# A change to a kernel

A Trainium2 kernel in raw Bass. Each change is traced through the code before it is run; then its result is given, and at the end why.

## The inputs

From the reference program:

~~~python
kernel_name = 'mk_flamingo_gated_d2_seqx_r4_7e93fa'
~~~

The reference program's inputs, by name, type and shape:

~~~text
x: float32 [4, 1024, 256]
ctx_1024: float32 [4, 154, 256]
g_xattn: float32 [2]
g_ffn: float32 [2]
L0_xattn_Wq: float32 [256, 256]
L0_xattn_bq: float32 [256]
L0_xattn_Wk: float32 [256, 256]
L0_xattn_bk: float32 [256]
L0_xattn_Wv: float32 [256, 256]
L0_xattn_bv: float32 [256]
L0_xattn_Wo: float32 [256, 256]
L0_xattn_bo: float32 [256]
L0_ffn_gate_w: float32 [256, 64]
L0_ffn_shared_gate_w: float32 [256, 1]
L0_ffn_shared_gate_up_w: float32 [256, 1024]
L0_ffn_shared_down_w: float32 [512, 256]
L0_ffn_expert_gate_up_w: float32 [64, 256, 256]
L0_ffn_expert_down_w: float32 [64, 128, 256]
L1_ffn_W_exp: float32 [256, 1024]
L1_ffn_b_exp: float32 [1024]
L1_ffn_up_weights: float32 [10, 512, 2, 2]
L1_ffn_up_bias: float32 [1024]
L1_ffn_down_weights: float32 [10, 512, 2, 2]
L1_ffn_W_con: float32 [1024, 256]
L1_ffn_b_con: float32 [256]
L1_ffn_down_bias: float32 [256]
~~~

## The kernel

This version passes the check below. Parts that the changes do not touch are left out, as marked.

~~~python
from collections import deque
from contextlib import ExitStack
import numpy as np
import concourse.bass as bass
from concourse import mybir
F32 = mybir.dt.float32
F32R = mybir.dt.float32r
BF16 = mybir.dt.bfloat16
F16 = mybir.dt.float16
I32 = mybir.dt.int32
U32 = mybir.dt.uint32
ALU = mybir.AluOpType
ACT = mybir.ActivationFunctionType
AX = mybir.AxisListType
P = 128
# ... lines 16 to 19 left out
HD = DIM // HEADS
# ... lines 21 to 24 left out
HALF = 512
HT = HALF // P
HALVES = TOKENS // HALF
CD = DIM // P
STACK = 96
NK = HEADS + PAIRS
EXPERTS, TOPK, CAP = 64, 8, 128
INNER, SHARED = 128, 512
SK = SHARED // P
HID = 1024
# ... lines 35 to 40 stand in the diff
SUMS = 2
BURST = 4
NB = 16
NA = CAP // NB
EG = P // NA
ROWS1 = STACK + 4
FAR = 4096.0
# ... lines 48 to 55 left out
BEHIND = 4
# ... lines 57 to 60 left out
class Ring:
    def __init__(self, aps, full=None, free=None):
        self.aps, self.full, self.free, self.turn = list(aps), full, free, {}
    def book(self, key, count=1):
        for i in range(count):
            self.turn[key, i] = len(self.turn)
    def place(self, key, i=0):
        return self.turn[key, i] % len(self.aps)
    def lap(self, key, i=0):
        return self.turn[key, i] // len(self.aps)
    def ap(self, key, i=0):
        return self.aps[self.place(key, i)]
    def vacant(self, key, i=0):
        return self.free[self.place(key, i)], self.lap(key, i)
    def filled(self, key, i=0):
        return self.full[self.place(key, i)], self.lap(key, i) + 1
    def freed(self, key, i=0):
        return self.free[self.place(key, i)], self.lap(key, i) + 1
    def fills(self, key, i=0):
        return self.full[self.place(key, i)]
    def frees(self, key, i=0):
        return self.free[self.place(key, i)]
# ... lines 83 to 85 left out
    def up(self):
        self.n += 1
        return 1
class Stream:
    def __init__(self, plan):
        self.plan, self.steps = plan, deque()
    def add(self, name, steps):
        self.steps.extend((name, s) for s in steps)
        return name
    def step(self, n=1):
        for _ in range(n):
            if self.steps:
                self.plan.extend(self.steps.popleft()[1])
# ... lines 99 to 120 left out
def plan_first():
# ... lines 122 to 156 left out
                late.add("after", after_steps(q // GROUPS))
        after = sets[i + 2] if i + 2 < len(sets) else []
# ... lines 159 to 171 left out
    back = Stream(plan)
    back.add(("shared", 0), shared_steps(0)[:SHARED_EARLY])
    for i in range(TAIL_TILES):
        late.step()
        plan += [("hots", i + AHEAD), ("place", i)]
        if i in SHARED_AT:
            back.step()
    late.drain()
    back.drain()
    return plan
def shared_steps(h):
    steps = [[("sh_weights",), ("sh_split", 0)]] if h == 0 else []
    steps.append([("sh_up", h, 0)])
    steps += [[("sh_inner", h, k), ("sh_up", h, k + 1)] for k in range(SK - 1)]
    steps.append([("sh_inner", h, SK - 1)])
    if h + 1 < HALVES:
        steps[-4].append(("sh_load", h + 1))
        steps[-1].append(("sh_split", h + 1))
    return steps + [[("sh_down", h, two)] for two in range(HT // 2)]
# ... lines 191 to 206 stand in the diff
    return steps
def plan_experts():
    plan = [("load_expert", e) for e in range(3)]
    back, fusing = Stream(plan), Stream(plan)
    for h in range(HALVES - LATE):
        back.add(("shared", h), shared_steps(h)[0 if h else SHARED_EARLY:])
    fusing.add("fuse", fuse_steps())
    for i in range(TAIL_TILES, TILES):
        if i + AHEAD < TILES:
            plan.append(("hots", i + AHEAD))
        plan.append(("place", i))
        back.step()
    plan.append(("lists",))
# ... lines 220 to 226 stand in the diff
                plan.append((work, n - lag))
            if work == "gate_up":
# ... lines 229 to 235 stand in the diff
    back.drain()
    return plan
def norm_units(kind, h):
    return [("stats", kind, h), ("rstd", kind, h), ("norm", kind, h)]
PEAKS_FROM, PEAKS_AT = 4, (1, 1, 1, 1, 4, 1, 1, 1, 1, 4)
WEIGHTS_FROM = 8
BURST_AT = (8, 13)
def burst(h, b, peak):
    up = [("up", h, BURST * b + k) for k in range(BURST)]
# ... lines 245 to 247 left out
def beside(h, c):
    units, peak = [], []
    if h + 1 < HALVES:
        at = c - PEAKS_FROM
        if 0 <= at < len(PEAKS_AT):
            peak = [("peak", h + 1, t, two) for t in range(HT) for two in range(PAIRS // 2)]
            peak = peak[sum(PEAKS_AT[:at]):sum(PEAKS_AT[:at + 1])]
# ... lines 255 to 284 left out
        for b, at in enumerate(BURST_AT):
# ... lines 286 to 290 left out
def plan_last():
# ... lines 292 to 314 left out
    for n in range(20 * (HALVES + 1)):
# ... lines 316 to 327 left out
        if h == 0:
            assert c < WEIGHTS_FROM or not late.steps
            if WEIGHTS_FROM <= c < WEIGHTS_FROM + 4:
                plan.append(("split_up", 2 * (c - WEIGHTS_FROM)))
            elif c in (WEIGHTS_FROM + 4, WEIGHTS_FROM + 5):
                plan.append(("split_con", 4 * (c - WEIGHTS_FROM - 4)))
            if c == WEIGHTS_FROM + 1:
                plan += [("clear_v1", 1), ("load_v1", 1)]
        plan += beside(h, c)
    return plan
MISC = {"keys": 1, "values": 1, "turn_q": CD, "project_q": 1, "normalize": 1, "turn_att": CD,
# ... lines 339 to 345 stand in the diff
            ring.book(unit, counts[unit[0]])
def build(nc, D, out):
    ctx = ExitStack()
    with ctx:
        sem = lambda name: ctx.enter_context(nc.semaphore(name))
        sems = lambda name, n: [sem(f"{name}{i}") for i in range(n)]
        def sb(name, shape, dt, scope=ctx):
            return scope.enter_context(nc.sbuf_tensor(name, list(shape), dt))
        psum = ctx.enter_context(nc.psum_tensor("psum", [P, 8, 512], F32))
        bank = [psum[:, i, :] for i in range(8)]
        score_bank, o_bank, o_bank1, out_bank = bank[0:5], bank[5], bank[2], bank[3:5]
        first, experts, last = plan_first(), plan_experts(), plan_last()
        norm_no = {u[1:]: i for i, u in enumerate(v for v in first + last if v[0] == "stats")}
        misc = Ring(bank[6:8], sems("misc_full", 2), sems("misc_free", 2))
        for plan in (first, experts):
            book(misc, plan, MISC)
        fused = Ring(bank[4:6], sems("fused_full", 2), sems("fused_free", 2))
        book(fused, experts, FUSING)
# ... lines 364 to 439 left out
        with ExitStack() as scope:
            s1 = lambda n, s, d: sb(n, s, d, scope)
# ... lines 442 to 448 left out
            sh_inner = s1("shared_inner", [P, 2, SK, HALF], F32R)
            a_iota = s1("a_iota", [P, 4, NA, EG], BF16)
            b_iota = s1("b_iota", [P, NB, EXPERTS], BF16)
            lane_no = s1("lane_no", [P, 1], F32)
            spare_row = s1("spare_row", [P, 1], F32)
            diag = s1("diag", [P, NB, EG], F32)
            spare_at = s1("spare_at", [P, 1], F32)
            numbers = s1("token_numbers", [P, 2, NB], F32)
            hot_a = [s1(f"hot_a{i}", [P, 4, NA, EG], BF16) for i in range(HOTS)]
            numbered = [s1(f"numbered{i}", [P, 4, NA, EG], F16) for i in range(HOTS)]
            hot_b = [s1(f"hot_b{i}", [P, NB, EXPERTS], BF16) for i in range(HOTS)]
            lists = s1("lists", [P, 4, NB, EG], F32)
            lists_b = s1("lists_b", [P, 4, NB], F32)
            by_expert = s1("by_expert", [EXPERTS, P], F32)
            tokens = s1("tokens", [P, EXPERTS], U32)
            sum_rows = s1("sum_rows", [P, EXPERTS], U32)
            listed = s1("listed", [P, 3, EXPERTS], F32)
            expert_w = [s1(f"expert_w{i}", [P, 3, DIM], F32) for i in range(8)]
            got = [s1(f"got{i}", [P, ROW], F32) for i in range(6)]
            got_t = [s1(f"got_t{i}", [P, CD, P], F32) for i in range(3)]
            silu = [s1(f"silu{i}", [P, P], F32) for i in range(2)]
            inner = [s1(f"inner{i}", [P, P], F32) for i in range(3)]
            made = [s1(f"made{i}", [P, DIM], F32) for i in range(4)]
            bf_u = s1("butterfly_u", [P, HB, DIM + 1], F32)
# ... lines 473 to 478 stand in the diff
            own_part = [s1(f"stage_p{i}", [P, P], F32) for i in range(2)]
            sgu_staged, sd_staged = staging[:, 0:CD * 2 * SHARED], staging[:, CD * 2 * SHARED:CD * 2 * SHARED + SK * DIM]
        with ExitStack() as scope:
            s2 = lambda n, s, d: sb(n, s, d, scope)
            up_hi = s2("w_up_high", [P, CD, HID], F32R)
            con_hi = s2("w_con_high", [P, HB, DIM], F32R)
            feats = s2("feats3", [P, 2, CD, HALF], F32R)
# ... lines 486 to 503 left out
        stage_over = sem("stage_over")
        x_in, ident_in, gates_in, wq_in, bk_in = sems("x_in", HALVES), sem("ident_in"), sem("gates_in"), sem("wq_in"), sem("bk_in")
        wv_in, bo_in, wo_in, gate_w_in, upper_in = (sem(f"{n}_in") for n in ("wv", "bo", "wo", "gate_w", "upper"))
        ctx_in, wk_in, wk_laid, k_in, q_in = sem("ctx_in"), sem("wk_in"), sem("wk_laid"), *(
            [sems(f"{n}_in{i}_", 4) for i in range(2)] for n in "kq")
        rows_out, feats_out, sums_clear = sem("rows_out"), sem("feats_out"), sem("sums_clear")
        hot_in, lane_in, diag_in, sgu_in, exp_in, fuse_in, b_con_in = (
            sem(n) for n in ("hot_in", "lane_in", "diag_in", "sgu_in", "exp_in", "fuse_in", "b_con_in"))
        sh_in, sd_in, con_in, expert_in = sem("sh_in"), sem("sd_in"), sem("con_in"), sems("expert_in", 8)
        list_out, list_in, gathered, scattered = sem("list_out"), sem("list_in"), sems("gathered", 6), sems("scattered", SUMS)
        k1_in, v1_in, fetched_in = sems("k1_in", 2), sems("v1_in", 2), sems("fetched_in", SUMS)
        max_in, out_done = sems("max_in", 2), sem("out_done")
        pool_set, ln_var, ln_rstd, x_added, out_biased, hid_split = (
            sem(n) for n in ("pool_set", "ln_var", "ln_rstd", "x_added", "out_biased", "hid_split"))
        dve_own, ln_bn, ln_stats, ln_normed, bias_set = (
            sem(n) for n in ("dve_own", "ln_bn", "ln_stats", "ln_normed", "bias_set"))
        keys_split, queries_split, weighted, masked, rows_set, summed = (
# ... lines 521 to 528 stand in the diff
            sem(n) for n in ("tanh_done", "keys_rounded", "queries_rounded", "clipped", "logged", "exped", "kept", "gate_exped"))
        feats_set, hot_a_set, got_turned, silu_set, sh_silu_set, sh_rounded, part_set, across_own = (
            sem(n) for n in ("feats_set", "hot_a_set", "got_turned", "silu_set", "sh_silu_set", "sh_rounded", "part_set", "across_own"))
        peak_rounded, feats_rounded, w_rounded = (sem(n) for n in ("peak_rounded", "feats_rounded", "w_rounded"))
        scored, weighed, placed, turned_got, gated, downed, out_made = (
            sem(n) for n in ("scored", "weighed", "placed", "turned_got", "gated", "downed", "out_made"))
        FIRST = len(CHUNKS)
# ... lines 536 to 540 left out
        def send(engine, stage, stack, landed, parts=((0, 0), (0, 32), (1, 64))):
# ... lines 542 to 551 left out
        def tensor_program(T):
            def turn(kind, ring, key, src):
                for c in range(CD):
# ... lines 555 to 561 left out
                    m.then_inc(ring.fills(key, c), 1)
            def project_keys(b):
# ... lines 564 to 573 left out
                m.then_inc(misc.fills(key), 1)
            def project_values(b):
# ... lines 576 to 584 left out
                m.then_inc(misc.fills(key), 1)
# ... lines 586 to 600 left out
            def attention_scores(n, base, size, free, q_stacks, k_stacks, row, head_at, rest_at):
                h, g, j = CHUNKS[n]
                q, k, to = q_stacks[h % len(q_stacks)], k_stacks[h // 2 % 2], score_bank[n % size]
# ... lines 604 to 657 left out
            def project_o(h, two):
# ... lines 659 to 672 left out
                m.then_inc(misc.fills(key), 1)
            def turn_rows(h):
                turn(("r", h), misc, ("turn_rows", h), rows)
            def gate(h):
# ... lines 677 to 679 left out
                T.wait_ge(*misc.freed(("turn_rows", h), CD - 1))
# ... lines 681 to 685 left out
                m.then_inc(misc.fills(key), 1)
            def count(h):
# ... lines 688 to 701 left out
                m.then_inc(misc.fills(key), 1)
            def sh_up(h, k):
                key = ("sh_up", h, k)
                if k == 0:
                    T.wait_ge(sh_split, 4 + h if h else 3)
                for half in range(2):
                    if shared_banks(h).lap(key, half):
                        T.wait_ge(*shared_banks(h).vacant(key, half))
                    for n, (pw, pf) in enumerate(PRODUCTS):
# ... lines 711 to 715 left out
                    m.then_inc(shared_banks(h).fills(key, half), 1)
            def sh_down(h, two):
                key = ("sh_down", h, two)
                if two == 0:
                    T.wait_ge(sh_inner_set, SK * (h + 1))
                    if h == 0:
                        T.wait_ge(sh_split, 4)
                T.wait_ge(*shared_banks(h).vacant(key))
                for i in range(2):
                    t = 2 * two + i
                    for k in range(SK):
                        for n, (pi, pw) in enumerate(PRODUCTS):
                            m = T.matmul(shared_banks(h).ap(key)[:, i * DIM:(i + 1) * DIM], sh_inner[:, pi, k, t * P:(t + 1) * P],
# ... lines 729 to 736 stand in the diff
                    T.wait_ge(*fused.freed(("inside", n - HB)))
                elif which:
                    if k == 0:
                        T.wait_ge(across_set, 6 * HB)
                elif k == 0:
                    T.wait_ge(exp_in, 16)
                    T.wait_ge(tokens_set, 1)
                if fused.lap(key):
                    T.wait_ge(*fused.vacant(key))
                T.matmul(fused.ap(key)[:, 0:width], matrix[n % 4][:, :], buf[:, k, 0:width], start=True,
                         stop=True).then_inc(fused.fills(key), 1)
            def turn_up(n):
                key, c, q = ("turn_up", n), n // 2, n % 2
                if n == 0:
                    T.wait_ge(across_set, 3 * HB)
                T.wait_ge(*fused.vacant(key))
                for i in range(4):
                    m = T.transpose(fused.ap(key)[:, i * P:(i + 1) * P], bf_v[:, 4 * q + i, c * P:(c + 1) * P], ident[:, :])
                m.then_inc(fused.fills(key), 1)
            def place(i):
# ... lines 757 to 764 left out
            def list_tokens():
                T.wait_ge(list_in, 64)
                T.transpose(bank[4][:, 0:EXPERTS], by_expert[:, :], ident[0:EXPERTS, 0:EXPERTS]).then_inc(placed, 1)
# ... lines 768 to 785 left out
            def down(e):
# ... lines 787 to 793 left out
            def peak(h, t, two):
# ... lines 795 to 800 left out
                for i in range(2):
# ... lines 802 to 808 left out
                    T.matmul(view[:, :, P:KEYS], q[0:STACK, p, t * P:(t + 1) * P], rest[:, 2 * i:2 * i + 2, 0:REST],
                             start=True, stop=True).then_inc(wide.fills(key, i), 1)
            def turn_peaks(h):
                key = ("peaks", h)
                T.wait_ge(*wide.freed(("peak", h, HT - 1, PAIRS // 2 - 1), 1))
# ... lines 814 to 816 left out
                m.then_inc(wide.fills(key), 1)
# ... lines 818 to 833 left out
            def normalize1(h, g):
# ... lines 835 to 839 left out
                m.then_inc(wide.fills(key), 1)
            def turn_f(h):
                turn(("f", h), wide, ("turn_f", h), normed1)
            def up(h, k):
                key = ("up", h, k)
                if k == 0:
                    for c in range(CD):
                        T.wait_ge(*wide.freed(("turn_f", h), c))
                if h == 0 and k % 2 == 0:
                    T.wait_ge(con_split, k // 2 + 1)
                T.wait_ge(*wide.vacant(key))
                for i, (pw, pf) in enumerate(PRODUCTS):
                    for c in range(CD):
                        m = T.matmul(wide.ap(key), up_parts[pw][:, c, k * P:(k + 1) * P], feats[:, pf, c, :],
                                     start=i == 0 and c == 0, stop=i == 2 and c == CD - 1)
                m.then_inc(wide.fills(key), 1)
            def out_part(h, b, k):
# ... lines 857 to 860 left out
                for t in range(HT):
                    if n == 0 and t % 2 == 0:
                        T.wait_ge(*late.freed(("sh_down", HALVES - 1, t // 2)))
                    if k == 0 and t % 2 == 0 and n:
                        T.wait_ge(out_added, n // BURST * 2 - 1 + t // 2)
                    for q, (ph, pw) in enumerate(PRODUCTS):
                        m = T.matmul(out_bank[t // 2][:, t % 2 * DIM:(t % 2 + 1) * DIM],
                                     hidden[k][:, ph, t * P:(t + 1) * P], con_parts[pw][:, BURST * b + k, :],
                                     start=k == 0 and q == 0 and t % 2 == 0,
                                     stop=k == BURST - 1 and q == 2 and t % 2 == 1)
                m.then_inc(out_made, 1)
# ... lines 872 to 878 stand in the diff
            for n, plan in enumerate((first, experts, last)):
                if n:
                    T.drain().then_inc(stage_over, 1)
                    T.wait_ge(stage_over, 5 * n)
                for name, *of in plan:
                    if name in units:
                        units[name](*of)
        def scalar_program(A):
            def evacuate(ring, key, dst, i=0):
                A.wait_ge(*ring.filled(key, i))
# ... lines 889 to 894 left out
            def key_round(b):
                if b:
                    wait_all(A, k_in[(b - 1) % 2], (b - 1) // 2 + 1)
                A.wait_ge(*misc.freed(("keys", b)))
# ... lines 899 to 904 left out
            def q_feats_(h):
                if h:
                    A.wait_ge(*misc.filled(("project_q", h - 1, CD - 1)))
                for c in range(CD):
                    evacuate(misc, ("turn_q", h), q_feats[:, c, :], c).then_inc(misc.frees(("turn_q", h), c), 1)
            def clip(n):
# ... lines 911 to 913 left out
                A.activation(weights[n % 9][:, :], score_bank[n % 5], ACT.Relu, scale=-1.0).then_inc(clipped, 1)
# ... lines 915 to 917 left out
            def exp(n):
                A.wait_ge(logged, n + 1)
                A.activation(weights[n % 9][:, :], weights[n % 9][:, :], ACT.Exp, scale=-1.0).then_inc(exped, 1)
            def keep(group):
                h, g = group // GROUPS, group % GROUPS
                if g == 0 and h >= 2:
                    A.wait_ge(*misc.filled(("normalize", h - 2, HT - 1)))
                A.wait_ge(weighed, 2 * group + 2)
                A.activation(turned[h % 2][:, g, :], o_bank, ACT.Copy).then_inc(kept, 1)
            def att_feats(h):
                if h:
                    A.wait_ge(*misc.filled(("gate", h - 1)))
                    A.wait_ge(feats_out, 16 * h)
                for c in range(CD):
                    evacuate(misc, ("turn_att", h), row_feats[:, c, :], c).then_inc(misc.frees(("turn_att", h), c), 1)
            def row_feats_(h):
                A.wait_ge(*misc.filled(("project_o", h, 1)))
                for c in range(CD):
                    evacuate(misc, ("turn_rows", h), row_feats[:, c, :], c).then_inc(misc.frees(("turn_rows", h), c), 1)
            def gate_exp(h):
                A.wait_ge(*misc.freed(("gate", h)))
                A.activation(probs[:, :, :], probs[:, :, :], ACT.Exp)
                A.activation(small[h % 2][:, 1, :], small[h % 2][:, 1, :], ACT.Exp, scale=-1.0).then_inc(gate_exped, 1)
# ... lines 941 to 945 left out
            def sh_split_(h):
                if h:
                    A.wait_ge(*shared_banks(h - 1).filled(("sh_up", h - 1, SK - 1), 1))
# ... lines 949 to 953 left out
            def sh_up(h, k):
                n, key = SK * h + k, ("sh_up", h, k)
                if n >= 3:
                    A.wait_ge(sh_inner_set, n - 2)
                A.wait_ge(*shared_banks(h).filled(key, 0))
                A.activation(sh_silu[n % 3][:, :], shared_banks(h).ap(key, 0), ACT.Silu).then_inc(shared_banks(h).frees(key, 0), 1)
            def sh_inner_(h, k):
                n = SK * h + k
                if h and k == 0:
                    A.wait_ge(*shared_banks(h - 1).filled(("sh_down", h - 1, 1)))
# ... lines 964 to 986 stand in the diff
                elif k == 0:
                    A.wait_ge(across_set, HB * n)
                A.activation(dst[:, k, 0:width], src[:, k, 0:width], ACT.Copy,
                             scale=taps[:, 2 * which, s, k:k + 1]).then_inc(across_own, 1)
            def turn_up(n):
                key, c, q = ("turn_up", n), n // 2, n % 2
                A.wait_ge(*fused.filled(key))
                A.activation(w_up[:, c, 4 * q * P:4 * (q + 1) * P], fused.ap(key), ACT.Copy).then_inc(fused.frees(key), 1)
            def hots(i):
# ... lines 996 to 998 left out
                A.activation(numbered[i % HOTS][:, :, :, :], hot_a[i % HOTS][:, :, :, :], ACT.Copy,
                             scale=numbers[:, i // NB, i % NB:i % NB + 1]).then_inc(hot_a_set, 1)
# ... lines 1001 to 1023 left out
            def turn_peaks(h):
                if h:
                    A.wait_ge(max_in[(h - 1) % 2], 64 * ((h - 1) // 2 + 1))
                A.wait_ge(*wide.filled(("peaks", h)))
                A.activation(peak_t[:, 0, :], wide.ap(("peaks", h))[0:HEADS, :], ACT.Copy,
                             scale=-1.0).then_inc(peak_rounded, 1)
# ... lines 1030 to 1034 left out
            def weigh1(group, part):
                if part:
                    if group >= 2:
                        A.wait_ge(*wide.filled(("normalize1", (group - 2) // GROUPS, (group - 2) % GROUPS)))
                    A.wait_ge(weighed, 2 * KEPT1 + 2 * group + 2)
                    A.activation(turned1[group % 2][:, :], o_bank1, ACT.Copy).then_inc(kept, 1)
            def split_up(q):
                cols = slice(q * P, (q + 2) * P)
                if q == 0:
                    A.wait_ge(*late.freed(("sh_down", HALVES - 1, 1)))
# ... lines 1045 to 1052 left out
            def up(h, k):
                n, key = HB * h + k, ("up", h, k)
                if n >= 2:
                    A.wait_ge(hid_split, n - 1)
                A.wait_ge(*wide.filled(key))
                A.activation(whole[n % 2][:, :], wide.ap(key), ACT.Gelu,
                             bias=hid_bias[:, k:k + 1]).then_inc(wide.frees(key), 1)
# ... lines 1060 to 1082 left out
        def vector_program(V):
# ... lines 1084 to 1105 left out
            def norm(kind, h):
                n = norm_no[kind, h]
                if kind == "q":
                    to = normed
                    if h:
                        V.wait_ge(*misc.filled(("turn_q", h - 1), CD - 1))
                elif kind == "r":
                    to = rows
# ... lines 1114 to 1116 left out
                else:
                    to = normed1
# ... lines 1119 to 1170 left out
            def set_values(b):
                key, to, by = ("values", b), values[b % 2], lambda v: v.rearrange("p (h d) -> p h d", d=HD)
# ... lines 1173 to 1272 left out
            def position(h):
                key = ("count", h)
                counts = misc.ap(key)[:, 0:HT * EXPERTS].rearrange("p (t n) -> p t n", n=EXPERTS)
                V.wait_ge(*misc.filled(key))
                V.scalar_tensor_tensor(picked[:, :, :], masks[:, :, :], -FAR, counts, ALU.mult,
                                       ALU.add).then_inc(misc.frees(key), 1)
                V.wait_ge(*misc.freed(key))
# ... lines 1280 to 1291 left out
            def sh_weights():
                for n in range(2):
                    part = slice(n * 2 * SHARED, (n + 1) * 2 * SHARED)
                    V.wait_ge(sh_rounded, n + 1)
                    V.tensor_tensor(w_sgu[:, 1, part], sgu_staged[:, part], w_sgu[:, 0, part].bitcast(F32),
                                    ALU.subtract).then_inc(sh_split, 1)
            def sh_split_(h):
                V.wait_ge(sh_rounded, 3 if h == 0 else SH_ROUNDED(h, 0))
                V.tensor_tensor(sh_parts[:, 1], sh_feats[:, :], sh_parts[:, 0].bitcast(F32),
                                ALU.subtract).then_inc(sh_split, 1)
                if h == 0:
                    V.wait_ge(sh_rounded, 4)
                    V.tensor_tensor(w_sd[:, 1], sd_staged, w_sd[:, 0].bitcast(F32),
                                    ALU.subtract).then_inc(sh_split, 1)
            def sh_up(h, k):
                n, key = SK * h + k, ("sh_up", h, k)
                V.wait_ge(*shared_banks(h).freed(key, 0))
                V.wait_ge(*shared_banks(h).filled(key, 1))
                V.tensor_tensor(sh_silu[n % 3][:, :], sh_silu[n % 3][:, :], shared_banks(h).ap(key, 1),
                                ALU.mult).then_inc(shared_banks(h).frees(key, 1), 1)
            def sh_inner_(h, k):
                n = SK * h + k
                V.wait_ge(sh_rounded, SH_ROUNDED(h, k + 1))
                V.tensor_tensor(sh_inner[:, 1, k, :], sh_silu[n % 3][:, :], sh_inner[:, 0, k, :].bitcast(F32),
                                ALU.subtract).then_inc(sh_inner_set, 1)
            def sh_down(h, two):
                key = ("sh_down", h, two)
                V.wait_ge(*shared_banks(h).filled(key))
                for i in range(2):
                    t = HT * h + 2 * two + i
# ... lines 1322 to 1337 stand in the diff
                at = o if which else k
                V.wait_ge(across_own, HB * n + k + 1)
                V.scalar_tensor_tensor(dst[:, k, 0:width], src[:, o, 0:width], taps[:, 2 * which + 1, s, at:at + 1],
                                       dst[:, k, 0:width], ALU.mult, ALU.add).then_inc(across_set, 1)
            def set_hid_bias():
                V.wait_ge(across_set, 3 * HB)
                V.tensor_tensor(hid_bias[:, :], bf_v[:, :, DIM], up_bias[:, :], ALU.add)
            def set_out_bias():
# ... lines 1346 to 1348 left out
                V.tensor_scalar(b_out[:, :], b_out[:, :], tg[:, 3:4], None, ALU.mult)
            def hots(i):
                if i == 0:
                    V.wait_ge(hot_in, 32)
                    V.wait_ge(lane_in, 16)
                    V.scalar_tensor_tensor(numbers[:, 1, :], b_iota[:, :, 0], float(P), lane_no[:, 0:1].to_broadcast([P, NB]),
                                           ALU.mult, ALU.add).then_inc(dve_own, own.up())
# ... lines 1356 to 1374 left out
            def set_tokens():
# ... lines 1376 to 1385 left out
                V.scalar_tensor_tensor(listed[:, 0, :], listed[:, 1, :], spare_at[:, 0:1], listed[:, 2, :],
                                       ALU.mult, ALU.add).then_inc(dve_own, own.up())
                V.wait_ge(dve_own, own.n)
                V.tensor_copy(sum_rows[:, :], listed[:, 0, :]).then_inc(tokens_set, 1)
            def gate_up(e):
# ... lines 1391 to 1393 left out
                V.tensor_tensor(inner[e % 3][:, :], silu[e % 2][:, :], bank[2][:, P:2 * P],
                                ALU.mult).then_inc(inner_set, 1)
            def down(e):
# ... lines 1397 to 1418 left out
            def peak(h, t, two):
                key = ("peak", h, t, two)
                for i in range(2):
                    p = 2 * two + i
                    view = wide.ap(key, i)[:, 0:2 * KEYS].rearrange("p (a k) -> p a k", a=2)
                    V.wait_ge(*wide.filled(key, i))
                    V.tensor_reduce(peaks[h % 2][:, t, 2 * p:2 * p + 2], view, AX.X,
                                    ALU.max).then_inc(wide.frees(key, i), 1)
            def turn_peaks(h):
                key = ("peaks", h)
                V.wait_ge(peak_rounded, h + 1)
                V.scalar_tensor_tensor(peak_t[:, 1, :], wide.ap(key)[0:HEADS, :], -1.0, peak_t[:, 0, :].bitcast(F32),
                                       ALU.mult, ALU.subtract).then_inc(wide.frees(key), 1)
            def normalize1(h, g):
                key, to = ("normalize1", h, g), att1[g % 2]
# ... lines 1434 to 1436 left out
                V.wait_ge(*wide.filled(key))
                V.reciprocal(s, view[:, :, :, HD]).then_inc(dve_own, own.up())
                V.wait_ge(dve_own, own.n)
                V.tensor_tensor(to[:, :, :].rearrange("p t (j d) -> p t j d", d=HD), view[:, :, :, 0:HD],
                                s.unsqueeze(3).to_broadcast([P, HT, 4, HD]), ALU.mult).then_inc(wide.frees(key), 1)
                V.wait_ge(*wide.freed(key))
# ... lines 1443 to 1454 left out
            def turn_f(h):
                key = ("turn_f", h)
                for c in range(CD):
                    V.wait_ge(feats_rounded, CD * h + c + 1)
                    V.tensor_tensor(feats[:, 1, c, :], wide.ap(key, c), feats[:, 0, c, :].bitcast(F32),
                                    ALU.subtract).then_inc(wide.frees(key, c), 1)
            def up(h, k):
                n, b = HB * h + k, (2 * h + k // BURST) - 1
                if b >= 0:
                    V.wait_ge(out_made, BURST * b + k % BURST + 1)
                V.wait_ge(*wide.freed(("up", h, k)))
                V.tensor_copy(hidden[k % BURST][:, 0, :], whole[n % 2][:, :]).then_inc(hid_cast, 1)
            def out_add(h, b, k):
                if k == BURST - 1:
# ... lines 1469 to 1472 left out
                    for two in range(HT // 2):
                        xs = x[:, HT * h + 2 * two:HT * h + 2 * two + 2, :].rearrange("p i f -> p (i f)")
                        if b:
                            V.wait_ge(out_added, 2 * n - 1 + two)
                        V.scalar_tensor_tensor(xs, out_bank[two], tg[:, 3:4], xs, ALU.mult,
                                               ALU.add).then_inc(out_added, 1)
            set_masks()
            units = {"stats": stats_, "norm": norm, "key_mask": key_mask, "bias_parts": set_bias_parts, "key_rest": key_rest,
# ... lines 1481 to 1487 stand in the diff
                     "normalize1": normalize1, "split_up": split_up, "split_con": split_con,
                     "turn_f": turn_f, "up": up, "out": out_add}
            for n, plan in enumerate((first, experts, last)):
                if n:
                    V.drain().then_inc(stage_over, 1)
                    V.wait_ge(stage_over, 5 * n)
                for name, *of in plan:
                    if name in units:
                        units[name](*of)
        def gpsimd_program(G):
# ... lines 1498 to 1516 left out
            def gather(e):
                if e == 0:
                    G.wait_ge(tokens_set, 1)
# ... lines 1520 to 1531 left out
            def clear_v1(i):
                G.wait_ge(*late.freed(("sh_down", HALVES - 1, 1)))
                clear_values(values1[i:i + 1])
            def add_experts(h, i):
                if h:
                    G.wait_ge(fetched_in[i], 16 * (h + 1))
                    if h >= HALVES - LATE:
                        G.wait_ge(*late.freed(("sh_down", h, 1)))
# ... lines 1540 to 1575 left out
        def sync_program(S):
# ... lines 1577 to 1582 left out
            def load_wk():
                for g in range(GROUPS):
                    to = wk_by_group[:, g, :, :].rearrange("p c (s a d) -> p (c s) a d", a=2, d=HD)
# ... lines 1586 to 1660 left out
            def load_v1(b):
# ... lines 1662 to 1665 left out
                src, to = D["ctx"][b], values1[b % 2]
# ... lines 1667 to 1722 left out
        def _(_):
            tensor_program(nc.tensor)
        @block.scalar
        def _(_):
            scalar_program(nc.scalar)
        @block.vector
        def _(_):
            vector_program(nc.vector)
        @block.gpsimd
        def _(_):
            gpsimd_program(nc.gpsimd)
        @block.sync
        def _(_):
# ... lines 1736 to 1771 left out
def tap_rows(w):
    own, other = np.empty((STAGES, HID), w.dtype), np.empty((STAGES, HID), w.dtype)
# ... lines 1774 to 1780 left out
def laid_out(i):
# ... lines 1782 to 1807 left out
    taps = np.empty((4, STAGES, HID), i["L1_ffn_up_weights"].dtype)
    taps[0], taps[1] = tap_rows(i["L1_ffn_up_weights"])
    taps[2], taps[3] = tap_rows(i["L1_ffn_down_weights"])
    at = np.arange(HID)
    for s in range(INSIDE):
        taps[1, s] = taps[1, s][at ^ (1 << s)]
# ... lines 1814 to 1830 left out
~~~

## The check

Each version is built for the chip and then run in the instruction-level simulator with its race detector on. The run must end, and the outputs must be finite and agree with the reference within bounds. A version can fail by a data race, a semaphore race, a deadlock, NaN or inf, wrong values, a read of memory that it has not written, or a refusal by the build. The simulator fills memory that was never written with NaN and refuses most reads of bytes that still belong to an earlier tile.

## Change 1, to the kernel above

~~~diff
--- before.py
+++ after.py
@@ -35,6 +35,9 @@
 HB = HID // P
 STAGES = 10
 INSIDE = 7
+TOGETHER = (((0, 1), (2, 3), (4, 5), (6,)), ((6,), (5, 4), (3, 2), (1, 0)))
+ROUNDS = len(TOGETHER[0])
+MOVED = [(which, i) for which in range(2) for i in range(ROUNDS) if len(TOGETHER[which][i]) == 2]
 EPS = 1e-5
 ROW = DIM + EXPERTS
 NL = EXPERTS + 1
@@ -191,16 +194,16 @@
 def fuse_steps():
     steps = []
     for which in range(2):
-        first = which * INSIDE * HB
-        inside = [[("matrix", first), ("matrix", first + 1)]] + [[] for _ in range(INSIDE * HB - 1)]
-        for n in range(INSIDE * HB):
-            if n + 2 < INSIDE * HB:
+        first = which * ROUNDS * HB
+        inside = [[("matrix", first), ("matrix", first + 1)]] + [[] for _ in range(ROUNDS * HB - 1)]
+        for n in range(ROUNDS * HB):
+            if n + 2 < ROUNDS * HB:
                 inside[n].append(("matrix", first + n + 2))
             inside[n].append(("inside", first + n))
         across = [[("across", 3 * which + i, k) for k in range(q, q + 2)] for i in range(STAGES - INSIDE)
                   for q in range(0, HB, 2)]
         if which == 0:
-            steps += inside + across + [[("turn_up", n)] for n in range(2 * CD)]
+            steps += [[("taps",)], []] + inside + across + [[("turn_up", n)] for n in range(2 * CD)]
             steps += [[("hid_bias",)]] + [[] for _ in range(4)]
         else:
             steps += across + inside + [[("out_bias",)]]
@@ -220,7 +223,7 @@
     back.step(3)
     plan.append(("tokens",))
     stages = (("down", 5), ("gate_up", 4), ("turn", 3), ("gather", 0))
-    share = len(back.steps) - BEHIND
+    share, fuses, slot = len(back.steps) - BEHIND, len(fusing.steps), 0
     for n in range(EXPERTS + 5):
         for work, lag in stages:
             if 0 <= n - lag < EXPERTS:
@@ -229,7 +232,9 @@
                 if n * share // EXPERTS != (n + 1) * share // EXPERTS and len(back.steps) > BEHIND:
                     back.step()
             elif work != "gather":
-                fusing.step(1 + (n % 8 == 0 and work == "down"))
+                if slot * fuses // (2 * EXPERTS) != (slot + 1) * fuses // (2 * EXPERTS):
+                    fusing.step()
+                slot += 1
         if n + 3 < EXPERTS:
             plan.append(("load_expert", n + 3))
     fusing.drain()
@@ -339,7 +344,7 @@
         "project_o": 1, "turn_rows": CD, "gate": 1, "count": 1, "sh_up": 2, "sh_down": 1}
 SHARED_LATE = {"sh_up": 2, "sh_down": 1}
 WIDE = {"turn_q1": CD, "peak": 2, "peaks": 1, "normalize1": 1, "turn_f": CD, "up": 1}
-FUSING = {"inside": 1, "turn_up": 1}
+FUSING = {"taps": 1, "inside": 1, "turn_up": 1}
 def book(ring, plan, counts):
     for unit in plan:
         if unit[0] in counts:
@@ -473,6 +478,8 @@
             bf_v = s1("butterfly_v", [P, HB, DIM + 1], F32)
             swaps = s1("swaps", [P, INSIDE, P], F32)
             taps = s1("taps", [P, 4, STAGES, HB], F32)
+            coef = s1("coef", [P, 2, ROUNDS, 4, HB], F32)
+            both_swaps = s1("both_swaps", [P, INSIDE // 2, P], F32)
             up_bias = s1("up_bias", [P, HB], F32)
             down_bias = s1("down_bias", [P, DIM], F32)
             matrix = [s1(f"stage_m{i}", [P, P], F32) for i in range(4)]
@@ -521,8 +528,8 @@
             sem(n) for n in ("keys_split", "queries_split", "weighted", "masked", "rows_set", "summed"))
         hot_b_set, hot_a_seen, listed_set, tokens_set, inner_set, made_set = (
             sem(n) for n in ("hot_b_set", "hot_a_seen", "listed_set", "tokens_set", "inner_set", "made_set"))
-        sh_split, sh_mult, sh_inner_set, matrix_set, across_set = (
-            sem(n) for n in ("sh_split", "sh_mult", "sh_inner_set", "matrix_set", "across_set"))
+        sh_split, sh_mult, sh_inner_set, matrix_set, across_set, coef_set = (
+            sem(n) for n in ("sh_split", "sh_mult", "sh_inner_set", "matrix_set", "across_set", "coef_set"))
         x_first, x_att, hid_cast, con_split, out_added = (
             sem(n) for n in ("x_first", "x_att", "hid_cast", "con_split", "out_added"))
         tanh_done, keys_rounded, queries_rounded, clipped, logged, exped, kept, gate_exped = (
@@ -729,8 +736,20 @@
                                          w_sd[:, pw, k * DIM:(k + 1) * DIM], start=k == 0 and n == 0,
                                          stop=k == SK - 1 and n == 2)
                 m.then_inc(shared_banks(h).fills(key), 1)
+            def move_taps():
+                key = ("taps",)
+                T.wait_ge(fuse_in, 48)
+                for n, (which, i) in enumerate(MOVED):
+                    s, t = TOGETHER[which][i]
+                    T.matmul(fused.ap(key)[:, 2 * HB * n:2 * HB * (n + 1)], swaps[:, s, :],
+                             taps[:, 2 * which:2 * which + 2, t, :], start=True, stop=True)
+                at = 2 * HB * len(MOVED)
+                for n in range(INSIDE // 2):
+                    m = T.matmul(fused.ap(key)[:, at + P * n:at + P * (n + 1)], swaps[:, 2 * n, :], swaps[:, 2 * n + 1, :],
+                                 start=True, stop=True)
+                m.then_inc(fused.fills(key), 1)
             def inside(n):
-                key, which, s, k = ("inside", n), n // (INSIDE * HB), n // HB % INSIDE, n % HB
+                key, which, s, k = ("inside", n), n // (ROUNDS * HB), n // HB % ROUNDS, n % HB
                 buf, width = (w_con, DIM) if which else (bf_u, DIM + 1)
                 T.wait_ge(matrix_set, n + 1)
                 if s:
@@ -872,7 +891,7 @@
             units = {"keys": project_keys, "values": project_values, "turn_q": turn_q, "project_q": project_q,
                      "scores": scores, "weigh": weigh, "normalize": normalize, "turn_att": turn_att,
                      "project_o": project_o, "turn_rows": turn_rows, "gate": gate, "count": count,
-                     "sh_up": sh_up, "sh_down": sh_down, "inside": inside, "turn_up": turn_up, "place": place,
+                     "sh_up": sh_up, "sh_down": sh_down, "taps": move_taps, "inside": inside, "turn_up": turn_up, "place": place,
                      "tokens": list_tokens, "turn": turn_got, "gate_up": gate_up, "down": down,
                      "turn_q1": turn_q1, "peak": peak, "peaks": turn_peaks, "scores1": scores1,
                      "weigh1": weigh1, "normalize1": normalize1, "turn_f": turn_f, "up": up, "out": out_part}
@@ -964,23 +983,22 @@
                 A.wait_ge(*shared_banks(h).freed(("sh_up", h, k), 1))
                 A.activation(sh_inner[:, 0, k, :], sh_silu[n % 3][:, :], ACT.Copy).then_inc(sh_rounded, 1)
             def stage_matrix(n):
-                which, s, k = n // (INSIDE * HB), n // HB % INSIDE, n % HB
-                s = INSIDE - 1 - s if which else s
+                which, i, k = n // (ROUNDS * HB), n // HB % ROUNDS, n % HB
                 if n == 0:
-                    A.wait_ge(fuse_in, 48)
+                    A.wait_ge(coef_set, 1)
                 if n >= 2:
                     A.wait_ge(matrix_set, n - 1)
                 A.activation(own_part[n % 2][:, :], ident[:, :], ACT.Copy,
-                             scale=taps[:, 2 * which, s, k:k + 1]).then_inc(part_set, 1)
+                             scale=coef[:, which, i, 0, k:k + 1]).then_inc(part_set, 1)
             def inside(n):
-                key, which, k = ("inside", n), n // (INSIDE * HB), n % HB
+                key, which, k = ("inside", n), n // (ROUNDS * HB), n % HB
                 buf, width = (w_con, DIM) if which else (bf_u, DIM + 1)
                 A.wait_ge(*fused.filled(key))
                 A.activation(buf[:, k, 0:width], fused.ap(key)[:, 0:width], ACT.Copy).then_inc(fused.frees(key), 1)
             def across(n, k):
                 which, s, src, dst, width = ACROSS[n]
                 if n == 0 and k == 0:
-                    A.wait_ge(*fused.freed(("inside", INSIDE * HB - 1)))
+                    A.wait_ge(*fused.freed(("inside", ROUNDS * HB - 1)))
                     A.wait_ge(sh_split, 4)
                 elif n == 3 and k == 0:
                     A.wait_ge(con_in, 16)
@@ -1322,16 +1340,40 @@
                     m = V.scalar_tensor_tensor(x[:, t, :], shared_banks(h).ap(key)[:, i * DIM:(i + 1) * DIM], sgate[:, t:t + 1],
                                                x[:, t, :], ALU.mult, ALU.add)
                 m.then_inc(shared_banks(h).frees(key), 1)
+            def set_coef():
+                key, at = ("taps",), 2 * HB * len(MOVED)
+                V.wait_ge(*fused.filled(key))
+                V.tensor_copy(both_swaps[:, :, :].rearrange("p s n -> p (s n)"), fused.ap(key)[:, at:at + INSIDE // 2 * P])
+                for n, (which, i) in enumerate(MOVED):
+                    first, second = TOGETHER[which][i]
+                    own, other = taps[:, 2 * which, first, :], taps[:, 2 * which + 1, first, :]
+                    moved = fused.ap(key)[:, 2 * HB * n:2 * HB * (n + 1)].rearrange("p (a k) -> p a k", k=HB)
+                    V.tensor_tensor(coef[:, which, i, 0:2, :], taps[:, 2 * which:2 * which + 2, second, :],
+                                    own.unsqueeze(1).to_broadcast([P, 2, HB]), ALU.mult)
+                    m = V.tensor_tensor(coef[:, which, i, 2:4, :], moved, other.unsqueeze(1).to_broadcast([P, 2, HB]),
+                                        ALU.mult)
+                m.then_inc(fused.frees(key), 1)
+                for which, i in ((0, ROUNDS - 1), (1, 0)):
+                    m = V.tensor_copy(coef[:, which, i, 0:2, :], taps[:, 2 * which:2 * which + 2, TOGETHER[which][i][0], :])
+                m.then_inc(coef_set, 1)
             def stage_matrix(n):
-                which, s, k = n // (INSIDE * HB), n // HB % INSIDE, n % HB
-                s = INSIDE - 1 - s if which else s
-                if n == 0:
-                    V.wait_ge(fuse_in, 48)
+                which, i, k = n // (ROUNDS * HB), n // HB % ROUNDS, n % HB
+                stages = TOGETHER[which][i]
+                to = matrix[n % 4][:, :]
                 if n >= 4:
                     V.wait_ge(*fused.filled(("inside", n - 4)))
                 V.wait_ge(part_set, n + 1)
-                V.scalar_tensor_tensor(matrix[n % 4][:, :], swaps[:, s, :], taps[:, 2 * which + 1, s, k:k + 1],
-                                       own_part[n % 2][:, :], ALU.mult, ALU.add).then_inc(matrix_set, 1)
+                m = V.scalar_tensor_tensor(to, swaps[:, stages[-1], :], coef[:, which, i, 1, k:k + 1], own_part[n % 2][:, :],
+                                           ALU.mult, ALU.add)
+                if len(stages) == 2:
+                    m.then_inc(dve_own, own.up())
+                    V.wait_ge(dve_own, own.n)
+                    V.scalar_tensor_tensor(to, swaps[:, stages[0], :], coef[:, which, i, 2, k:k + 1], to, ALU.mult,
+                                           ALU.add).then_inc(dve_own, own.up())
+                    V.wait_ge(dve_own, own.n)
+                    m = V.scalar_tensor_tensor(to, both_swaps[:, min(stages) // 2, :], coef[:, which, i, 3, k:k + 1], to,
+                                               ALU.mult, ALU.add)
+                m.then_inc(matrix_set, 1)
             def across(n, k):
                 which, s, src, dst, width = ACROSS[n]
                 o = k ^ (1 << (s - INSIDE))
@@ -1481,7 +1523,7 @@
                      "set_values": set_values, "q_parts": q_parts, "weight": weight,
                      "divide": divide, "x_add": x_add, "shift": shift, "top": top_, "pick": pick,
                      "pick_rows": pick_rows, "count": count, "position": position, "sh_weights": sh_weights, "sh_split": sh_split_, "sh_up": sh_up,
-                     "sh_inner": sh_inner_, "sh_down": sh_down, "matrix": stage_matrix, "across": across,
+                     "sh_inner": sh_inner_, "sh_down": sh_down, "taps": set_coef, "matrix": stage_matrix, "across": across,
                      "hid_bias": set_hid_bias, "out_bias": set_out_bias, "hots": hots, "lists": set_lists,
                      "tokens": set_tokens, "gate_up": gate_up, "down": down, "add_experts": add_experts,
                      "key_split1": key_split1, "turn_q1": turn_q1, "peak": peak, "peaks": turn_peaks,
~~~

### Trace

1. The diff, hunk by hunk.
- Constants: `TOGETHER`, `ROUNDS` = 4, `MOVED`.
- `fuse_steps`: seven inside rounds become four, and a `("taps",)` step leads.
- `plan_experts`: `fusing.step` is spread over 128 slots.
- `FUSING`: `taps` books one place of `fused`, which is `bank[4:6]`.
- SBUF: `coef` and `both_swaps` are added.
- Semaphore: `coef_set` is added.
- Tensor: `move_taps` is added and `inside` is re-indexed.
- Scalar: `stage_matrix` waits on `coef_set` and reads `coef`.
- Vector: `set_coef` is added, and `stage_matrix` forms one or three products.
- Unit tables: `taps` is added for Tensor and Vector.

2. Constants. `MOVED` is (0,0), (0,1), (0,2), (1,1), (1,2), (1,3), six entries. HB = 1024/128 = 8. The tap matmuls fill 6 × 16 = 96 columns and the swap products 3 × 128 = 384, so 480 fp32 of 512 in one bank. Each matmul uses `start=True` on disjoint columns and nothing accumulates, so clearing the bits loses no data, as the Trainium skill's PSUM page describes. This fits.

3. Is the algebra right? An old stage matrix is A = Do + Dx·S, rows scaled per source partition. Two in sequence, as lhsT, give A1·A2 = Do1Do2 + Do1Dx2·S2 + Dx1(S1Do2S1)·S1 + Dx1(S1Dx2S1)·S1S2.
- `coef` 0 and 1 are `own` times the second stage's taps, and index 1 goes with `swaps[:, stages[-1], :]`.
- `coef` 2 and 3 are `other` times `moved`, which went through `swaps[:, s, :]` with s the first stage.
- Index 2 goes with `swaps[:, stages[0], :]` and index 3 with `both_swaps`.
- `min(stages) // 2` gives 0, 1, 2 for which = 0 and 2, 1, 0 for which = 1.
- Lone stage 6 gets plain copies at (0,3) and (1,0), and the down order 6, 5 … 0 is kept.
The values agree with the old product.

4. Counts of `matrix` and `inside`. There are 32 per side, n = 0..63. For n = 0, Scalar waits `coef_set` 1. For n = 2 it waits `matrix_set` 1, so own_part[0] has been consumed. For n = 4, Vector waits for `inside` 0 to be filled before rewriting matrix[0]. At n = 32 (which = 1, i = 0, lone stage), Tensor waits `across_set` 6·HB. At n = 63, Scalar waits `matrix_set` 62. The last trip adds no extra demand.

5. Do the three in-place Vector products race each other? The first two increment `dve_own` and each is followed by `V.wait_ge(dve_own, own.n)`. The third increments `matrix_set`, so Tensor cannot see a partial matrix. The name `own` is rebound only inside `set_coef`, which never calls `own.up()`. No hazard remains.

6. Who writes `coef` and `both_swaps` before the reads? `set_coef` writes all of both, and its last copy increments `coef_set`. Scalar waits for it, then increments `part_set`, and Vector's matrix step waits `part_set` n+1. Vector also lost its own `V.wait_ge(fuse_in, 48)`, but `set_coef` waits for the `taps` fill, which Tensor makes only after `fuse_in` 48. Both chains hold. Their operands are legal: each Vector instruction in `set_coef` has at most one PSUM input. Added SBUF is 2·4·4·8·4 = 1024 bytes plus 3·128·4 = 1536 bytes, 2560 per partition. The total cannot be formed.

7. Position of `taps` in the plan. With CD = 2 (two 256-column outputs share a 512-column bank), which = 0 gives 2 + 32 + 12 + 4 + 5 = 55 steps and which = 1 gives 12 + 32 + 1 = 45, so `fuses` = 100. At n = 0, `down` uses slot 0: 0 against 100//128 = 0, no step. `turn` uses slot 1: 0 against 200//128 = 1, so `("taps",)` is appended. A back step at n = 0 needs `share` ≥ 64, and the shared halves have about eight steps each, far fewer. Expert units on Tensor start only at n = 3. Tensor therefore runs `list_tokens` and then `move_taps`, adjacent.

8. Which bank does `move_taps` take? `fused` is booked over `experts`, and `taps` is its first unit, so turn 0, place 0, `bank[4]`, lap 0. `list_tokens` has just issued `T.transpose(bank[4][:, 0:EXPERTS], by_expert[:, :], ...).then_inc(placed, 1)`. That result must be taken out of bank 4 by `set_tokens`, which ends with `.then_inc(tokens_set, 1)`; its first lines are left out.

9. Is the evacuation of bank 4 ordered before the new matmuls? `move_taps` has one wait, `T.wait_ge(fuse_in, 48)`, a DMA completion for constants. It waits neither on `tokens_set` nor on a vacancy. Previously the first user of bank 4 was `inside` 0, and its branch `elif k == 0:` holds `T.wait_ge(tokens_set, 1)`. That wait still stands, but now it comes after the `taps` matmuls, and `inside` 0 has moved to bank 5. The first `MOVED` matmuls write columns 0:16 and later ones reach 96:480, covering all of 0:64 that the transpose wrote. Vector's queue order puts `set_coef` after `set_tokens`, but that orders only Vector's reads and does not hold Tensor back.

10. Could `fuse_in` carry the order by itself? The issuing lines are left out. For that, the load of swaps and taps would have to wait on `tokens_set`; nothing printed suggests it, and the separate `tokens_set` wait in `inside`, whose matrices already depend on `fuse_in`, speaks against it. The Trainium skill's PSUM page says that a TensorE write and a VectorE read of one bank and quadrant must be guarded by semaphore, and that the hardware does not arbitrate.

11. Later ring use. `inside` 1 is turn 2, bank 4, lap 1, and waits for free[0] ≥ 1, which `set_coef` gives on its last PSUM read. No cycle arises, since `set_coef` needs only the `taps` fill.

12. Weighing. Algebra, matrix counts and coefficient ordering close. The open fault is `move_taps` overwriting bank 4 with nothing ordering it after the token list is read. It stands on every schedule as an unordered pair, and wrong token numbers would only be its later consequence. The forecast is a data race on PSUM bank 4, with a hidden gate on the fuse loads as the remaining doubt.

Verdict before the run: it fails with a data race (chance of passing: 10 in 100).

### Result

The version failed with a data race.

~~~text
PsumBankConflict: PSUM bank conflict (core 0): DVE READ(psum) and the earlier PE WRITE(psum) both use PSUM bank 4, partitions 0-31, and nothing orders them: the earlier instruction is PE instruction #1394 and engine DVE is only synchronized with PE instructions through #1385.
Prior Instruction I-2238 :  PE Matmult out=[dt.float32@psum_set+2400:[[4096, 128], [1, 128]]] in=[dt.float32@swaps_set+640:[[896, 128], [1, 128]], dt.float32@swaps_set+512:[[896, 128], [1, 128]]] start_tensor_calc=True stop_tensor_calc=True tile_size=(128, 128) tile_position=(0, 0)  update:S[fused_full0]++1
Current Instruction I-12147 : DVE TensorScalarPtr wait:S[placed]>=33 out=[dt.float32@listed_set:[[192, 128], [1, 64]]] in=[dt.float32@psum_set+2048:[[4096, 128], [1, 64]], 0] op0=AluOpType.is_gt reverse0=False op1=AluOpType.bypass reverse1=False apply_transpose=False is_tensor_scalar_addr=False is_scalar_tensor_tensor=False is_tensor_tensor_scan=False negate_second_output=False 
~~~

## Trying a fix

Steps 8 and 9 found it: PE #1394, at `psum_set+2400`, is the last of nine `move_taps` matmuls; DVE's `listed` read at +2048 is synchronized only through #1385, the token transpose. Tensor must wait for `tokens_set` before the first matmul; the wait in `inside` comes too late.

~~~diff
--- before.py
+++ after.py
@@ -740,4 +740,5 @@
                 key = ("taps",)
                 T.wait_ge(fuse_in, 48)
+                T.wait_ge(tokens_set, 1)
                 for n, (which, i) in enumerate(MOVED):
                     s, t = TOGETHER[which][i]
~~~

`set_tokens` raises `tokens_set` in its last instruction, after its reads of bank 4, so all nine matmuls now follow them. The plan puts `tokens` before `taps`, and `set_tokens` needs only the transpose already issued, so no cycle is visible. No count or space changes. The remaining risk is a fault in the new coefficients, or a left-out wait, that the bank conflict hid; both look small. Chance of passing: 88 in 100.

The patched version passed the check.

The run confirms that Tensor's new wait closes the bank 4 pair, and the changed products agree with the reference; the patched version was not run on a chip. It cures the fault and gives up only the overlap of the taps matmuls with the token listing. The wait left in `inside` is now redundant. The forecast that `set_tokens` "needs only the transpose already issued" guesses at its left-out lines; the pass shows only no deadlock.

## Why change 1 failed

Two engines that use one PSUM bank and quadrant need a semaphore between them, by the Trainium skill's PSUM page. Before the change, `inside` 0 was the first unit of `fused` on that bank and held `T.wait_ge(tokens_set, 1)`. By that page a chip raises a collision error and mostly gives bad data if the two accesses overlap in time. The first four tap matmuls also overwrite the very columns being read.

The trace in hindsight. Steps 8 and 9 decided it. Step 6 is false where it says "`set_coef` writes all of both". For the lone rounds (0,3) and (1,0) only `coef[:, which, i, 0:2, :]` is written, and 2:4 stays unwritten. It is harmless because `stage_matrix` reads indices 2 and 3 only when `len(stages) == 2`. Step 7 leaned on the left-out `LATE` for its "far fewer", but the gap between the two instruction numbers fits the adjacency it claimed. Step 10's doubt over hidden gating of the fuse loads is settled, since the message says that nothing orders the pair. Step 8 relied on the left-out first lines of `set_tokens`, and the message prints that read.

To carry over. When a new unit becomes the first booked on a bank of a PSUM ring, check that a wait of its own, or one earlier in its engine's queue, orders it after the bank's earlier use outside the ring. Lap 0 has no vacancy wait, and a wait left in the former first unit comes too late.
